# A change to a kernel

A Trainium2 kernel in raw Bass. Each change is traced through the code before it is run; then its result is given, and at the end why.

## The reference

~~~python
import numpy as np
import jax
import jax.numpy as jnp
def _softmax(x, axis=-1):
    return jax.nn.softmax(x, axis=axis)
def _gelu(x):
    return jax.nn.gelu(x, approximate=True)
def _silu(x):
    return jax.nn.silu(x)
def _sigmoid(x):
    return jax.nn.sigmoid(x)
def _layernorm(x, axis=-1, eps=1e-05):
    m = jnp.mean(x, axis=axis, keepdims=True)
    v = jnp.var(x, axis=axis, keepdims=True)
    return (x - m) / jnp.sqrt(v + eps)
def _scatter_add(tgt, idx, src, axis=0):
    return tgt.at[idx].add(src)
def _segment_sum(src, seg, n):
    return jax.ops.segment_sum(src, seg, n)
kernel_name = 'mk_gnn_preln_d2_gnn_r64_66c376'
def setup_inputs(seed: int=0):
    np.random.seed(seed)
    _w = jnp.asarray
    def _rec_inputs():
        import jax
        import jax.numpy as jnp
        _gk = jax.random.key(seed)
        x = -0.0001006 + 1 * jax.random.normal(jax.random.fold_in(_gk, 1), (100000, 48), jnp.float32)
        src = jax.random.randint(jax.random.fold_in(_gk, 2), (25000,), 0, 100000, jnp.int32)
        dst = jnp.minimum((100000 * jax.random.uniform(jax.random.fold_in(_gk, 3), (25000,)) ** 2.0).astype(jnp.int32), 99999)
        _o = jnp.argsort(dst, stable=True)
        src = src[_o]
        dst = dst[_o]
        edge_attr_32 = 0.000189758 + 1.00013 * jax.random.normal(jax.random.fold_in(_gk, 12), (25000, 32), jnp.float32)
        edge_weight = jax.random.uniform(jax.random.fold_in(_gk, 14), (25000,), jnp.float32, 0.0, 0.999998)
        return (x, src, dst, edge_attr_32, edge_weight)
    x, src, dst, edge_attr_32, edge_weight = _rec_inputs()
    def _L0_gnn_setup():
        import jax, jax.numpy as jnp
        import numpy as np
        N_NODES = 100000
        N_EDGES = 25000
        D_IN = 48
        D_OUT = 48
        key = jax.random.key(seed)
        k1, k2, k3, k4, k5 = jax.random.split(key, 5)
        x = jax.random.normal(k1, (N_NODES, D_IN), dtype=jnp.float32)
        init_range = np.sqrt(6.0 / (D_IN + D_OUT)).astype(np.float32)
        w = jax.random.uniform(k2, (D_IN, D_OUT), dtype=jnp.float32, minval=-init_range, maxval=init_range)
        b = jnp.zeros((D_OUT,), dtype=jnp.float32)
        edge_src = jax.random.randint(k3, (N_EDGES,), 0, N_NODES, dtype=jnp.int32)
        edge_dst = jax.random.randint(k4, (N_EDGES,), 0, N_NODES, dtype=jnp.int32)
        adj_vals = jax.random.uniform(k5, (N_EDGES,), dtype=jnp.float32)
        return {'x': x, 'w': w, 'b': b, 'edge_src': edge_src, 'edge_dst': edge_dst, 'adj_vals': adj_vals}
    _L0_gnn_all = _L0_gnn_setup()
    _L0_gnn_in = {k: v for k, v in _L0_gnn_all.items() if k in ('w', 'b')}
    del _L0_gnn_all
    def _L1_gnn_setup():
        import jax, jax.numpy as jnp
        import numpy as np
        N_NODES = 100000
        key = jax.random.key(seed)
        k1, k2, k3, k4, k5, k6 = jax.random.split(key, 6)
        node_dim, edge_dim, hidden = (48, 32, 128)
        E = 25000
        x = jax.random.normal(k1, (N_NODES, node_dim), dtype=jnp.float32)
        edge_index = jax.random.randint(k2, (2, E), 0, N_NODES, dtype=jnp.int64)
        edge_attr = jax.random.normal(k3, (E, edge_dim), dtype=jnp.float32)
        in_dim = 2 * node_dim + edge_dim
        s1 = 1.0 / np.sqrt(in_dim)
        s2 = 1.0 / np.sqrt(hidden)
        W1 = jax.random.uniform(k4, (in_dim, hidden), minval=-s1, maxval=s1, dtype=jnp.float32)
        b1 = jax.random.uniform(k5, (hidden,), minval=-s1, maxval=s1, dtype=jnp.float32)
        W2 = jax.random.uniform(k6, (hidden, node_dim), minval=-s2, maxval=s2, dtype=jnp.float32)
        b2 = jnp.zeros((node_dim,), dtype=jnp.float32)
        return {'x': x, 'edge_index': edge_index, 'edge_attr': edge_attr, 'W1': W1, 'b1': b1, 'W2': W2, 'b2': b2}
    _L1_gnn_all = _L1_gnn_setup()
    _L1_gnn_in = {k: v for k, v in _L1_gnn_all.items() if k in ('W1', 'b1', 'W2', 'b2')}
    del _L1_gnn_all
    return {'x': x, 'src': src, 'dst': dst, 'edge_attr_32': edge_attr_32, 'edge_weight': edge_weight, 'L0_gnn_w': _L0_gnn_in['w'], 'L0_gnn_b': _L0_gnn_in['b'], 'L1_gnn_W1': _L1_gnn_in['W1'], 'L1_gnn_b1': _L1_gnn_in['b1'], 'L1_gnn_W2': _L1_gnn_in['W2'], 'L1_gnn_b2': _L1_gnn_in['b2']}
def reference(x, src, dst, edge_attr_32, edge_weight, L0_gnn_w, L0_gnn_b, L1_gnn_W1, L1_gnn_b1, L1_gnn_W2, L1_gnn_b2):
    import jax
    import jax.numpy as jnp
    def _L0_gnn_ref(x, w, b, edge_src, edge_dst, adj_vals):
        import jax, jax.numpy as jnp
        import numpy as np
        N_NODES = 100000
        N_EDGES = 25000
        D_IN = 48
        D_OUT = 48
        xw = jnp.matmul(x, w)
        msgs = adj_vals[:, None] * xw[edge_src]
        agg = jax.ops.segment_sum(msgs, edge_dst, num_segments=N_NODES)
        return jax.nn.relu(agg + b)
    def _L1_gnn_ref(x, edge_index, edge_attr, W1, b1, W2, b2):
        import jax, jax.numpy as jnp
        import numpy as np
        N_NODES = 100000
        src, dst = (edge_index[0], edge_index[1])
        x_i = x[dst]
        x_j = x[src]
        tmp = jnp.concatenate([x_i, x_j, edge_attr], axis=1)
        h = jax.nn.relu(tmp @ W1 + b1)
        msg = h @ W2 + b2
        out = jax.ops.segment_sum(msg, dst, num_segments=N_NODES)
        return out
    edge_index = jnp.stack([src, dst])
    h = jnp.maximum(_layernorm(x, axis=-1), 0.0)
    x = x + _L0_gnn_ref(h, L0_gnn_w, L0_gnn_b, src, dst, edge_weight)
    h = jnp.maximum(_layernorm(x, axis=-1), 0.0)
    x = x + _L1_gnn_ref(h, edge_index, edge_attr_32, L1_gnn_W1, L1_gnn_b1, L1_gnn_W2, L1_gnn_b2)
    return x
_drawn_inputs = setup_inputs
def setup_inputs(seed=0):
    import zlib
    import numpy as np
    out = dict(_drawn_inputs(seed))
    spreads = {'L0_gnn_b': (0.0, 0.1), 'L1_gnn_b2': (0.0, 0.1)}
    factors = {'L1_gnn_b1': 4.336}
    for name, (base, spread) in spreads.items():
        noise = np.random.default_rng([zlib.crc32(name.encode()), seed]).standard_normal(out[name].shape)
        drawn = base * np.exp(spread * noise) if base else spread * noise
        out[name] = jnp.asarray(drawn.astype(out[name].dtype))
    for name, factor in factors.items():
        out[name] = (out[name] * factor).astype(out[name].dtype)
    return out
~~~

## The kernel

This version passes the check below.

~~~python
import concourse.bass as bass
from concourse import mybir
from contextlib import ExitStack
N, D, E = 100000, 48, 25000
DE, HID = 32, 128
P = 128
GT = 4
GE = GT * P
NG = -(-E // GE)
SLOTS = 4
AHEAD1, AHEAD2 = 28, 28
CHUNK = 28
ROWS = -(-N // (P * CHUNK)) * CHUNK
NPAD = ROWS * P
SPARE = GE
TABLE = NPAD + SPARE
NC = ROWS // CHUNK
BESIDE1, BESIDE2 = 2, 2
EPS = 1e-5
def gnn_kernel(nc, x, ids, dst_rows, ew, ea, w, b, w1, b1, w2, b2, out):
    f32, i32 = mybir.dt.float32, mybir.dt.int32
    ALU, ACT, AX = mybir.AluOpType, mybir.ActivationFunctionType, mybir.AxisListType
    assert ROWS % CHUNK == 0 and NC <= AHEAD1 < NG - 2 and NC <= AHEAD2 < NG - 2 and AHEAD1 % SLOTS == AHEAD2 % SLOTS == 0
    table = nc.dram_tensor("table", (TABLE, 2 * D), f32, kind="Internal").ap()
    table_parts = table.rearrange("n (k d) -> (n k) d", k=2)
    x_v = x.rearrange("(p r) d -> p (r d)", p=P)
    table_v = table[0:NPAD, :].rearrange("(p r) d -> p (r d)", p=P)
    table_spare = table[NPAD:TABLE, :].rearrange("(p r) d -> p (r d)", p=P)
    out_v = out[0:NPAD, :].rearrange("(p r) d -> p (r d)", p=P)
    out_spare = out[NPAD:TABLE, :].rearrange("(p r) d -> p (r d)", p=P)
    with ExitStack() as ctx:
        def sb(name, shape, dt=f32):
            return ctx.enter_context(nc.sbuf_tensor(name, shape, dt))
        def sem(name):
            return ctx.enter_context(nc.semaphore(name))
        def slot_sems(name):
            return [sem(f"{name}{s}") for s in range(SLOTS)]
        ident = sb("ident", [P, P])
        earlier = sb("earlier", [P, GE])
        spare_i = sb("spare_i", [P, GT], i32)
        spare = sb("spare", [P, GT])
        w_sb = sb("w_sb", [D + 1, D + 1])
        w1_sb = sb("w1_sb", [P, HID])
        w2_sb = sb("w2_sb", [HID, D])
        b1_sb = sb("b1_sb", [1, HID])
        ones = sb("ones", [1, P])
        b_sb = sb("b_sb", [P, D])
        b2_sb = sb("b2_sb", [P, D])
        eps = sb("eps", [P, 1])
        sum_row_all = sb("sum_row_all", [P, NG * GT], i32)
        row_all = sb("row_all", [P, NG * GT], i32)
        tot_all = sb("tot_all", [P, NG * GT * D])
        count_all = sb("count_all", [P, NG * GT])
        idx = sb("idx", [P, SLOTS, 2 * GT], i32)
        weight = sb("weight", [P, SLOTS, GT])
        dst_line = sb("dst_line", [1, SLOTS, GE], i32)
        dst_row = sb("dst_row", [P, SLOTS, GE], i32)
        dst_col = sb("dst_col", [P, SLOTS, GT])
        raw1 = sb("raw1", [P, SLOTS, GT, D])
        raw2 = sb("raw2", [P, SLOTS, GT, 2, 2 * D])
        x1 = sb("x1", [P, SLOTS, 2 * GT, D])
        cat = sb("cat", [P, SLOTS, GT, 2 * D + DE])
        same = sb("same", [P, 2, GT, GE])
        wh = sb("wh", [P, SLOTS, GT, D + 1])
        xc = sb("xc", [P, SLOTS, 2 * GT, D])
        sq = sb("sq", [P, SLOTS, 2 * GT, D])
        var = sb("var", [P, SLOTS, 2 * GT])
        std = sb("std", [P, SLOTS, 2 * GT])
        sumT = sb("sumT", [P, 2, GE])
        row = sb("row", [P, SLOTS * max(BESIDE1, BESIDE2), GT], i32)
        tot = sb("tot", [P, SLOTS * max(BESIDE1, BESIDE2), GT * D])
        scratch = sb("scratch", [P, GT, GE], mybir.dt.bfloat16)
        n_before = sb("n_before", [P, GT])
        offset = sb("offset", [P, GT])
        lead = sb("lead", [P, GT])
        row_f = sb("row_f", [P, GT])
        total = sb("total", [P, 2 * GT])
        rstd = sb("rstd", [P, 2 * GT])
        scale = sb("scale", [P, GT])
        bias2 = sb("bias2", [P, SLOTS, GT, D])
        catT = sb("catT", [P, GE])
        hid = sb("hid", [P, GT, HID])
        node_rows = sb("node_rows", [P, SLOTS, CHUNK, 2, D])
        x_rows = sb("x_rows", [P, SLOTS, CHUNK, D])
        zero = sb("zero", [P, SPARE // P * 2 * D])
        def bank(name):
            return ctx.enter_context(nc.psum_tensor(name, [P, GE], f32))
        ps_sum = [bank(f"ps_sum{s}") for s in range(2)]
        ps_out = [bank(f"ps_out{s}") for s in range(2)]
        ps_catT = bank("ps_catT")
        ps_hid = bank("ps_hid")
        masks, masks_ready, spare_ready = sem("masks"), sem("masks_ready"), sem("spare_ready")
        consts_loaded, w_loaded, bias_loaded = sem("consts_loaded"), sem("w_loaded"), sem("bias_loaded")
        consts_set, bias_filled = sem("consts_set"), sem("bias_filled")
        zero_ready, spare_stored = sem("zero_ready"), sem("spare_stored")
        vector_step = sem("vector_step")
        dst_spread = sem("dst_spread")
        pool_turns = sem("pool_turns")
        class Layer:
            def __init__(self, n):
                self.loaded = slot_sems(f"loaded{n}_")
                self.gathered = slot_sems(f"gathered{n}_")
                self.added = sem(f"added{n}")
                self.centred = sem(f"centred{n}")
                self.squared = sem(f"squared{n}")
                self.var_ready = sem(f"var_ready{n}")
                self.std_ready = sem(f"std_ready{n}")
                self.row_ready = sem(f"row_ready{n}")
                self.h_ready = sem(f"h_ready{n}")
                self.summed = sem(f"summed{n}")
                self.sumT_ready = sem(f"sumT_ready{n}")
                self.product = sem(f"product{n}")
                self.tot_ready = sem(f"tot_ready{n}")
                self.staged = sem(f"staged{n}")
        one, two = Layer(1), Layer(2)
        transposed, catT_ready = sem("transposed"), sem("catT_ready")
        hidden, hid_ready = sem("hidden"), sem("hid_ready")
        x_loaded, table_stored = slot_sems("x_loaded"), slot_sems("table_stored")
        x_placed = sem("x_placed")
        rows_loaded, out_stored = slot_sems("rows_loaded"), slot_sems("out_stored")
        out_ready = sem("out_ready")
        def wait(eng, s, value):
            if not isinstance(value, int) or value > 0:
                eng.wait_ge(s, value)
        def steps(eng, start, end, body, turn=SLOTS):
            first = min(end, (start // turn + 1) * turn)
            turns = max(0, end - first) // turn
            for k in range(start, first):
                body(k, k % turn, k // turn)
            if turns:
                with eng.Fori(first // turn, first // turn + turns) as i:
                    for s in range(turn):
                        body(i * turn + s, s, i)
            for k in range(first + turns * turn, end):
                body(k, k % turn, k // turn)
        def phases(eng, body, *flags, cut=0):
            cuts = sorted({0, cut, NG, *(c for f in flags for c in f)})
            for a, z in zip(cuts, cuts[1:]):
                on = [f[0] <= a < f[1] for f in flags]
                steps(eng, a, z, lambda k, s, n: body(k, s, n, *on))
        def begun(g, back=1):
            return not isinstance(g, int) or g >= back
        block = ctx.enter_context(nc.Block())
        @block.sync
        def _(sp):
            sp.dma_start(b_sb[:, :], b.partition_broadcast(P)).then_inc(bias_loaded, 16)
            def load_x(c, s, n):
                wait(sp, x_placed, c - SLOTS + 1)
                sp.dma_start(x_rows[:, s, :, :].rearrange("p r d -> p (r d)"), x_v[:, bass.ts(c, CHUNK * D)])\
                    .then_inc(x_loaded[s], 16)
            def load1(g, s, n, with_x):
                wait(sp, one.h_ready, g - SLOTS + 1)
                sp.dma_start(idx[:, s, :], ids[:, bass.ts(g, 2 * GT)]).then_inc(one.loaded[s], 16)
                if with_x:
                    sp.dma_start(dst_line[:, s, :], dst_rows[bass.ts(g, GE)].rearrange("(a n) -> a n", a=1)).then_inc(one.loaded[s], 16)
                else:
                    sp.dma_start(dst_row[:, s, :], dst_rows[bass.ts(g, GE)].partition_broadcast(P)).then_inc(one.loaded[s], 16)
                sp.dma_start(weight[:, s, :], ew[:, bass.ts(g, GT)]).then_inc(one.loaded[s], 16)
            def load_both(g, s, n, with_x=True):
                load1(g, s, n, with_x)
                if with_x:
                    load_x(g, s, n)
            for g in range(SLOTS):
                load_both(g, g, 0)
            sp.dma_start(b2_sb[:, :], b2.partition_broadcast(P)).then_inc(consts_loaded, 16)
            sp.dma_start(w1_sb[:, :], w1).then_inc(consts_loaded, 16)
            sp.dma_start(w2_sb[:, :], w2).then_inc(consts_loaded, 16)
            sp.dma_start(b1_sb[:, :], b1.rearrange("(a n) -> a n", a=1)).then_inc(consts_loaded, 16)
            sp.wait_ge(masks_ready, 1)
            sp.dma_start(w_sb[0:D, 0:D], w).then_inc(w_loaded, 16)
            steps(sp, SLOTS, NC, load_both)
            steps(sp, NC, NG, lambda g, s, n: load_both(g, s, n, False))
            def load2(g, s, n):
                wait(sp, two.h_ready, g - SLOTS + 1)
                wait(sp, transposed, g - SLOTS + 1)
                sp.dma_start(idx[:, s, :], ids[:, bass.ts(g, 2 * GT)]).then_inc(two.loaded[s], 16)
                sp.dma_start(dst_row[:, s, :], dst_rows[bass.ts(g, GE)].partition_broadcast(P)).then_inc(two.loaded[s], 16)
                sp.dma_start(cat[:, s, :, 2 * D:], ea[:, bass.ts(g, GT), :]).then_inc(two.loaded[s], 16)
            def load_rows(c, s, n):
                wait(sp, out_ready, c - SLOTS + 1)
                sp.dma_start(node_rows[:, s, :, :, :].rearrange("p r k d -> p (r k d)"),
                             table_v[:, bass.ts(c, CHUNK * 2 * D)]).then_inc(rows_loaded[s], 16)
            def load2_rows(g, s, n):
                load2(g, s, n)
                load_rows(g, s, n)
            sp.wait_ge(one.h_ready, NG)
            for g in range(SLOTS):
                load2(g, g, 0)
            sp.wait_ge(one.added, 16 * GT * NG)
            for g in range(SLOTS):
                load_rows(g, g, 0)
            steps(sp, SLOTS, NC, load2_rows)
            steps(sp, NC, NG, load2)
            sp.wait_ge(two.added, 16 * GT * NG)
            for s in range(SLOTS):
                sp.wait_ge(out_stored[s], 16 * len(range(s, NC, SLOTS)))
            sp.wait_ge(spare_stored, 32)
        @block.gpsimd
        def _(pool):
            nc.gpsimd.memset(ident[:, :], 0.0).then_inc(masks, 1)
            nc.gpsimd.memset(earlier[:, :], 1.0).then_inc(masks, 1)
            pool.wait_ge(masks, 2)
            nc.gpsimd.affine_select(out=ident[:, :], in_=ident[:, :], compare_op=ALU.not_equal, fill=1.0,
                                    base=0, pattern=[[-1, P]], channel_multiplier=1).then_inc(masks, 1)
            nc.gpsimd.affine_select(out=earlier[:, :], in_=earlier[:, :], compare_op=ALU.is_gt, fill=0.0,
                                    base=GE - P, pattern=[[-1, GE]], channel_multiplier=1).then_inc(masks, 1)
            pool.wait_ge(masks, 4)
            nc.gpsimd.tensor_copy(w_sb[:, :], ident[0:D + 1, 0:D + 1]).then_inc(masks_ready, 1)
            nc.gpsimd.iota(spare_i[:, :], pattern=[[P, GT]], base=NPAD, channel_multiplier=1).then_inc(spare_ready, 1)
            def gather(source, to, s, column, done):
                pool.indirect_dma_start(to, None, source, bass.IndirectOffsetOnAxis(ap=idx[:, s, column:column + 1], axis=0),
                                        bounds_check=NPAD - 1, oob_is_err=False).then_inc(done, 16)
            def gather1(g, s, n, tiles, spread=False):
                pool.wait_ge(one.loaded[s], 48 * (n + 1))
                pool.sem_inc(pool_turns, 1)
                for t in tiles:
                    gather(x, raw1[:, s, t, :], s, t, one.gathered[s])
                if spread:
                    nc.gpsimd.partition_broadcast(dst_row[:, s, :], dst_line[:, s, :]).then_inc(dst_spread, 1)
            def gather2(g, s, n, tiles, spread=False):
                pool.wait_ge(two.loaded[s], 48 * (n + 1))
                pool.sem_inc(pool_turns, 1)
                for t in tiles:
                    gather(table, raw2[:, s, t, 0, :], s, GT + t, two.gathered[s])
                    gather(table, raw2[:, s, t, 1, :], s, t, two.gathered[s])
            def add(to, layer, g, o):
                pool.wait_ge(layer.staged, g + 1)
                wait(pool, layer.added, g * (16 * GT))
                pool.sem_inc(pool_turns, 1)
                for t in range(GT):
                    pool.indirect_dma_start(to, bass.IndirectOffsetOnAxis(ap=row[:, o, t:t + 1], axis=0),
                                            tot[:, o, t * D:(t + 1) * D], None, compute_op=ALU.add).then_inc(layer.added, 16)
            def run_layer(to, layer, gather_group, ahead, beside, start_ready):
                steps(pool, 0, NC, lambda g, s, n: gather_group(g, s, n, range(GT), spread=True))
                steps(pool, NC, ahead, lambda g, s, n: gather_group(g, s, n, range(GT)))
                start_ready()
                def gather_and_add(k, s, n):
                    for q in range(beside):
                        gather_group(k, s, n, range(q * GT // beside, (q + 1) * GT // beside))
                        add(to, layer, k * beside + (q - beside * ahead), beside * s + q)
                steps(pool, ahead, NG, gather_and_add)
                steps(pool, beside * (NG - ahead), NG, lambda g, o, n: add(to, layer, g, o), turn=SLOTS * beside)
            def table_ready():
                for s in range(SLOTS):
                    pool.wait_ge(table_stored[s], 16 * len(range(s, NC, SLOTS)))
                pool.wait_ge(spare_stored, 32)
            def out_started():
                for s in range(SLOTS):
                    pool.wait_ge(out_stored[s], 16 * len(range(s, NC, SLOTS)))
            run_layer(table_parts, one, gather1, AHEAD1, BESIDE1, table_ready)
            pool.wait_ge(one.added, 16 * GT * NG)
            run_layer(out, two, gather2, AHEAD2, BESIDE2, out_started)
        @block.vector
        def _(dve):
            nc.vector.memset(ones[:, :], 1.0).then_inc(consts_set, 1)
            nc.vector.memset(eps[:, :], EPS).then_inc(consts_set, 1)
            nc.vector.memset(wh[:, :, :, D:D + 1], 1.0).then_inc(consts_set, 1)
            nc.vector.memset(zero[:, :], 0.0).then_inc(zero_ready, 1)
            dve.wait_ge(bias_loaded, 16)
            for s in range(SLOTS):
                nc.vector.tensor_copy(node_rows[:, s, :, 1, :], b_sb[:, :].unsqueeze(1).broadcast_to([P, CHUNK, D]))\
                    .then_inc(bias_filled, 1)
            dve.wait_ge(spare_ready, 1)
            nc.vector.tensor_copy(spare[:, :], spare_i[:, :]).then_inc(consts_set, 1)
            dve.wait_ge(consts_set, 4)
            dve.wait_ge(masks, 4)
            def over_features(a):
                return a.unsqueeze(2).broadcast_to([P, a.shape[1], D])
            def chain(base):
                count = [0]
                def passed(*instructions):
                    for instruction in instructions:
                        instruction.then_inc(vector_step, 1)
                    count[0] += len(instructions)
                    dve.wait_ge(vector_step, base + count[0])
                return passed, count
            def compare(s):
                for t in range(GT):
                    last = nc.vector.tensor_scalar(same[:, s % 2, t, :], dst_row[:, s, :], dst_col[:, s, t:t + 1], None, ALU.is_equal)
                return last
            def total_of(rows):
                return nc.vector.tensor_reduce(total[:, 0:rows.shape[1]], rows, AX.X, ALU.add)
            def centre(layer, s, rows):
                count = rows.shape[1]
                nc.vector.scalar_tensor_tensor(out=xc[:, s, 0:count, :], in0=over_features(total[:, 0:count]), scalar=-1.0 / D,
                                               in1=rows, op0=ALU.mult, op1=ALU.add).then_inc(layer.centred, 1)
            STEPS1 = 8
            def group1(g, s, n, spread):
                passed, count = chain(g * STEPS1)
                dve.wait_ge(one.loaded[s], 48 * (n + 1))
                own = nc.vector.tensor_copy(dst_col[:, s, :], idx[:, s, GT:2 * GT])
                dve.wait_ge(one.gathered[s], 16 * GT * (n + 1))
                passed(own, total_of(raw1[:, s, :, :]))
                centre(one, s, raw1[:, s, :, :])
                away = nc.vector.tensor_tensor(offset[:, :], dst_col[:, s, :], spare[:, :], ALU.subtract)
                if spread:
                    dve.wait_ge(dst_spread, g + 1)
                wait(dve, one.summed, g - 1)
                compare(s)
                for t in range(GT):
                    last = nc.vector.scalar_tensor_tensor(
                        out=scratch[:, t, 0:(t + 1) * P], in0=dst_row[:, s, 0:(t + 1) * P], scalar=dst_col[:, s, t:t + 1],
                        in1=earlier[:, GE - (t + 1) * P:GE], op0=ALU.is_equal, op1=ALU.mult, accum_out=n_before[:, t:t + 1])
                dve.wait_ge(one.squared, g + 1)
                nc.vector.tensor_reduce(var[:, s, 0:GT], sq[:, s, 0:GT, :], AX.X, ALU.add).then_inc(one.var_ready, 1)
                passed(away, last)
                first = nc.vector.scalar_tensor_tensor(out=lead[:, :], in0=n_before[:, :], scalar=0.0, in1=offset[:, :],
                                                       op0=ALU.is_equal, op1=ALU.mult)
                dve.wait_ge(one.std_ready, g + 1)
                passed(first, nc.vector.reciprocal(rstd[:, 0:GT], std[:, s, 0:GT]))
                passed(nc.vector.tensor_tensor(scale[:, :], rstd[:, 0:GT], weight[:, s, :], ALU.mult),
                       nc.vector.tensor_tensor(row_f[:, :], lead[:, :], spare[:, :], ALU.add))
                nc.vector.scalar_tensor_tensor(out=wh[:, s, :, 0:D], in0=xc[:, s, 0:GT, :], scalar=0.0,
                                               in1=over_features(scale[:, :]), op0=ALU.max, op1=ALU.mult).then_inc(one.h_ready, 1)
                nc.vector.tensor_copy(row_all[:, bass.ts(g, GT)], row_f[:, :])
                nc.vector.tensor_scalar(sum_row_all[:, bass.ts(g, GT)], row_f[:, :], 2.0, 1.0, ALU.mult, ALU.add)\
                    .then_inc(one.row_ready, 1)
                assert count[0] == STEPS1, count
            phases(dve, group1, (0, NC))
            dve.wait_ge(consts_loaded, 64)
            def total2(g, s, passed):
                passed(nc.vector.tensor_tensor(bias2[:, s, :, :], b2_sb[:, :].unsqueeze(1).broadcast_to([P, GT, D]),
                                             over_features(count_all[:, bass.ts(g, GT)]), ALU.mult))
                dve.wait_ge(two.product, g + 1)
                nc.vector.tensor_tensor(tot_all[:, bass.ts(g, GT * D)], ps_out[s % 2][:, 0:GT * D],
                                        bias2[:, s, :, :].rearrange("p t d -> p (t d)"), ALU.add).then_inc(two.tot_ready, 1)
            STEPS2 = 5
            def group2(g, s, n):
                passed, count = chain(g * STEPS2 + NG * STEPS1)
                dve.wait_ge(two.loaded[s], 48 * (n + 1))
                own = nc.vector.tensor_copy(dst_col[:, s, :], idx[:, s, GT:2 * GT])
                dve.wait_ge(two.gathered[s], 32 * GT * (n + 1))
                parts = raw2[:, s, :, :, :].rearrange("p t k d -> p (t k) d")
                passed(own, nc.vector.scalar_tensor_tensor(out=x1[:, s, :, :], in0=parts[:, :, D:2 * D], scalar=0.0,
                                                           in1=parts[:, :, 0:D], op0=ALU.max, op1=ALU.add))
                passed(total_of(x1[:, s, :, :]))
                centre(two, s, x1[:, s, :, :])
                wait(dve, two.summed, g - 1)
                compare(s)
                dve.wait_ge(two.squared, g + 1)
                nc.vector.tensor_reduce(var[:, s, :], sq[:, s, :, :], AX.X, ALU.add).then_inc(two.var_ready, 1)
                if begun(g, 2):
                    total2(g - 2, (s - 2) % SLOTS, passed)
                else:
                    passed(nc.vector.memset(scratch[:, 0, 0:1], 0.0))
                dve.wait_ge(two.std_ready, g + 1)
                passed(nc.vector.reciprocal(rstd[:, :], std[:, s, :]))
                for k in range(2):
                    scales = rstd[:, :].rearrange("p (t k) -> p k t", k=2)[:, k, :]
                    last = nc.vector.scalar_tensor_tensor(
                        out=cat[:, s, :, k * D:(k + 1) * D], in0=xc[:, s, :, :].rearrange("p (t k) d -> p k t d", k=2)[:, k, :, :],
                        scalar=0.0, in1=over_features(scales), op0=ALU.max, op1=ALU.mult)
                last.then_inc(two.h_ready, 1)
                assert count[0] == STEPS2, count
            def start_out(c, s, n):
                dve.wait_ge(rows_loaded[s], (n + 1) * 16)
                wait(dve, out_stored[s], n * 16)
                nc.vector.scalar_tensor_tensor(out=x_rows[:, s, :, :], in0=node_rows[:, s, :, 1, :], scalar=0.0,
                                               in1=node_rows[:, s, :, 0, :], op0=ALU.max, op1=ALU.add).then_inc(out_ready, 1)
            def group2_rows(g, s, n, with_rows):
                group2(g, s, n)
                if with_rows:
                    start_out(g, s, n)
            phases(dve, group2_rows, (0, NC))
            passed, _ = chain(NG * (STEPS1 + STEPS2))
            for g in (NG - 2, NG - 1):
                total2(g, g % SLOTS, passed)
        @block.scalar
        def _(act):
            act.wait_ge(zero_ready, 1)
            act.dma_start(out_spare, zero[:, 0:SPARE // P * D]).then_inc(spare_stored, 16)
            act.dma_start(table_spare, zero[:, :]).then_inc(spare_stored, 16)
            act.wait_ge(consts_set, 4)
            def square(layer, g, s, count):
                act.wait_ge(layer.centred, g + 1)
                nc.scalar.activation(sq[:, s, 0:count, :], xc[:, s, 0:count, :], ACT.Square).then_inc(layer.squared, 1)
            def root(layer, g, s, count):
                act.wait_ge(layer.var_ready, g + 1)
                nc.scalar.activation(std[:, s, 0:count], var[:, s, 0:count], ACT.Sqrt, scale=1.0 / D, bias=eps[:, :])\
                    .then_inc(layer.std_ready, 1)
            def sums(layer, g, s, height):
                act.wait_ge(layer.summed, g + 1)
                wait(act, layer.product, g - 1)
                nc.scalar.activation(sumT[0:height, s % 2, :], ps_sum[s % 2][0:height, :], ACT.Copy).then_inc(layer.sumT_ready, 1)
            def total1(g, s):
                act.wait_ge(one.product, g + 1)
                product = ps_out[s % 2][:, 0:GT * (D + 1)].rearrange("p (t d) -> p t d", t=GT)
                nc.scalar.activation(count_all[:, bass.ts(g, GT)], product[:, :, D], ACT.Copy)
                nc.scalar.activation(tot_all[:, bass.ts(g, GT * D)].rearrange("p (t d) -> p t d", t=GT), product[:, :, 0:D],
                                     ACT.Copy).then_inc(one.tot_ready, 1)
            def stage(layer, rows, g, o, places):
                act.wait_ge(layer.tot_ready, g + 1)
                act.wait_ge(one.row_ready, g + 1)
                wait(act, layer.added, (g - places + 1) * (16 * GT))
                nc.scalar.activation(row[:, o, :], rows[:, bass.ts(g, GT)], ACT.Copy)
                nc.scalar.activation(tot[:, o, :], tot_all[:, bass.ts(g, GT * D)], ACT.Copy).then_inc(layer.staged, 1)
            def stage_some(layer, rows, k, s, ahead, beside):
                for q in range(beside):
                    stage(layer, rows, k * beside + (q + beside * (2 - ahead)), beside * ((s + 2) % SLOTS) + q, SLOTS * beside)
            def stage_rest(layer, rows, ahead, beside):
                steps(act, beside * (NG + 2 - ahead), NG, lambda g, o, n: stage(layer, rows, g, o, SLOTS * beside),
                      turn=SLOTS * beside)
            def place_x(c, s, n):
                act.wait_ge(x_loaded[s], (n + 1) * 16)
                wait(act, table_stored[s], n * 16)
                nc.scalar.activation(node_rows[:, s, :, 0, :], x_rows[:, s, :, :], ACT.Copy).then_inc(x_placed, 1)
                act.wait_ge(x_placed, c + 1)
                act.dma_start(table_v[:, bass.ts(c, CHUNK * 2 * D)], node_rows[:, s, :, :, :].rearrange("p r k d -> p (r k d)"))\
                    .then_inc(table_stored[s], 16)
            def group1(g, s, n, with_x, with_stage):
                square(one, g, s, GT)
                root(one, g, s, GT)
                if with_x:
                    place_x(g, s, n)
                if begun(g):
                    sums(one, g - 1, (s - 1) % SLOTS, D + 1)
                if begun(g, 2):
                    total1(g - 2, (s - 2) % SLOTS)
                if with_stage:
                    stage_some(one, sum_row_all, g, s, AHEAD1, BESIDE1)
            act.wait_ge(bias_filled, SLOTS)
            phases(act, group1, (0, NC), (AHEAD1 - 2, NG), cut=AHEAD1)
            total1(NG - 2, (NG - 2) % SLOTS)
            sums(one, NG - 1, (NG - 1) % SLOTS, D + 1)
            total1(NG - 1, (NG - 1) % SLOTS)
            stage_rest(one, sum_row_all, AHEAD1, BESIDE1)
            def group2(g, s, n, with_rows, with_stage):
                square(two, g, s, 2 * GT)
                root(two, g, s, 2 * GT)
                act.wait_ge(transposed, g + 1)
                nc.scalar.activation(catT[:, :], ps_catT[:, :], ACT.Copy).then_inc(catT_ready, 1)
                if begun(g):
                    sums(two, g - 1, (s - 1) % SLOTS, P)
                act.wait_ge(hidden, g + 1)
                nc.scalar.activation(hid[:, :, :].rearrange("p t d -> p (t d)"), ps_hid[:, :], ACT.Relu).then_inc(hid_ready, 1)
                if with_rows:
                    store_out(g, s, n)
                if with_stage:
                    stage_some(two, row_all, g, s, AHEAD2, BESIDE2)
            def store_out(c, s, n):
                act.wait_ge(out_ready, c + 1)
                act.dma_start(out_v[:, bass.ts(c, CHUNK * D)], x_rows[:, s, :, :].rearrange("p r d -> p (r d)"))\
                    .then_inc(out_stored[s], 16)
            phases(act, group2, (0, NC), (AHEAD2 - 2, NG), cut=AHEAD2)
            sums(two, NG - 1, (NG - 1) % SLOTS, P)
            stage_rest(two, row_all, AHEAD2, BESIDE2)
        @block.tensor
        def _(pe):
            pe.wait_ge(masks, 4)
            pe.wait_ge(consts_set, 4)
            pe.wait_ge(consts_loaded, 64)
            pe.wait_ge(w_loaded, 16)
            def tile(t, width=P):
                return slice(t * width, (t + 1) * width)
            def node_sums(layer, g, s, left, height):
                for t in range(GT):
                    last = nc.tensor.matmul(ps_sum[s % 2][0:height, :], left[:, t, :], same[:, s % 2, t, :],
                                            start=t == 0, stop=t == GT - 1)
                last.then_inc(layer.summed, 1)
            def product(layer, g, s, right, height, width):
                pe.wait_ge(layer.sumT_ready, g + 1)
                wait(pe, layer.tot_ready, g - 1)
                for t in range(GT):
                    last = nc.tensor.matmul(ps_out[s % 2][:, tile(t, width)], sumT[0:height, s % 2, tile(t)], right,
                                            start=True, stop=True)
                last.then_inc(layer.product, 1)
            def group1(g, s, n):
                pe.wait_ge(one.h_ready, g + 1)
                node_sums(one, g, s, wh[:, s, :, :], D + 1)
                if begun(g):
                    product(one, g - 1, (s - 1) % SLOTS, w_sb[:, :], D + 1, D + 1)
            steps(pe, 0, NG, group1)
            product(one, NG - 1, (NG - 1) % SLOTS, w_sb[:, :], D + 1, D + 1)
            def group2(g, s, n):
                pe.wait_ge(two.h_ready, g + 1)
                for t in range(GT):
                    last = nc.tensor.transpose(ps_catT[:, tile(t)], cat[:, s, t, :], ident[:, :])
                last.then_inc(transposed, 1)
                pe.wait_ge(catT_ready, g + 1)
                for t in range(GT):
                    nc.tensor.matmul(ps_hid[:, tile(t)], catT[:, tile(t)], w1_sb[:, :], start=True, stop=False)
                    last = nc.tensor.matmul(ps_hid[:, tile(t)], ones[:, :], b1_sb[:, :], start=False, stop=True)
                last.then_inc(hidden, 1)
                if begun(g):
                    product(two, g - 1, (s - 1) % SLOTS, w2_sb[:, :], HID, D)
                pe.wait_ge(hid_ready, g + 1)
                node_sums(two, g, s, hid, P)
            steps(pe, 0, NG, group2)
            product(two, NG - 1, (NG - 1) % SLOTS, w2_sb[:, :], HID, D)
def kernel(x, src, dst, edge_attr_32, edge_weight, L0_gnn_w, L0_gnn_b, L1_gnn_W1, L1_gnn_b1, L1_gnn_W2, L1_gnn_b2):
    import numpy as np
    import concourse.bacc as bacc
    from concourse.bass_utils import run_bass_kernel_spmd
    pad = NG * GE - E
    def tiles(a, fill):
        a = np.asarray(a)
        a = np.concatenate([a, np.full((pad,) + a.shape[1:], fill, a.dtype)])
        return np.ascontiguousarray(a.reshape((NG * GT, P) + a.shape[1:]).swapaxes(0, 1))
    src_t, dst_t = (tiles(a, fill).reshape(P, NG, GT) for a, fill in ((src, 0), (dst, N)))
    arrays = {
        "x": np.concatenate([np.asarray(x), np.zeros((NPAD - N, D), np.float32)]),
        "ids": np.ascontiguousarray(np.stack([src_t, dst_t], 2)).reshape(P, NG * 2 * GT),
        "dst_rows": np.concatenate([np.asarray(dst), np.full(pad, N, np.asarray(dst).dtype)]),
        "ew": tiles(edge_weight, 0),
        "ea": tiles(edge_attr_32, 0),
        "w": np.asarray(L0_gnn_w), "b": np.asarray(L0_gnn_b),
        "w1": np.asarray(L1_gnn_W1), "b1": np.asarray(L1_gnn_b1),
        "w2": np.asarray(L1_gnn_W2), "b2": np.asarray(L1_gnn_b2),
    }
    nc = bacc.Bacc("TRN2", target_bir_lowering=False, num_devices=1)
    args = {k: nc.dram_tensor(f"in_{k}", a.shape, mybir.dt.from_np(a.dtype), kind="ExternalInput").ap()
            for k, a in arrays.items()}
    out = nc.dram_tensor("out_rows", (TABLE, D), mybir.dt.float32, kind="ExternalOutput").ap()
    gnn_kernel(nc, **args, out=out)
    r = run_bass_kernel_spmd(nc, [{f"in_{k}": a for k, a in arrays.items()}], core_ids=[0])
    return r.results[0]["out_rows"][:N]
~~~

## The check

Each version is built for the chip and then run in the instruction-level simulator with its race detector on. The run must end, and the outputs must be finite and agree with the reference within bounds. A version can fail by a data race, a semaphore race, a deadlock, NaN or inf, wrong values, a read of memory that it has not written, or a refusal by the build. The simulator fills memory that was never written with NaN and refuses most reads of bytes that still belong to an earlier tile.

## Change 1, to the kernel above

~~~diff
--- before.py
+++ after.py
@@ -8,22 +8,25 @@
 GE = GT * P
 NG = -(-E // GE)
 SLOTS = 4
-AHEAD1, AHEAD2 = 28, 28
+AHEAD1, AHEAD2 = 28, 32
 CHUNK = 28
 ROWS = -(-N // (P * CHUNK)) * CHUNK
 NPAD = ROWS * P
 SPARE = GE
 TABLE = NPAD + SPARE
 NC = ROWS // CHUNK
+NF = 28
+FILL = ROWS // NF
 BESIDE1, BESIDE2 = 2, 2
 EPS = 1e-5
 def gnn_kernel(nc, x, ids, dst_rows, ew, ea, w, b, w1, b1, w2, b2, out):
     f32, i32 = mybir.dt.float32, mybir.dt.int32
     ALU, ACT, AX = mybir.AluOpType, mybir.ActivationFunctionType, mybir.AxisListType
-    assert ROWS % CHUNK == 0 and NC <= AHEAD1 < NG - 2 and NC <= AHEAD2 < NG - 2 and AHEAD1 % SLOTS == AHEAD2 % SLOTS == 0
+    assert ROWS % NF == 0 and NF <= AHEAD1 < NG - 2 and  NC <= AHEAD2 < NG - 2 and AHEAD1 % SLOTS == AHEAD2 % SLOTS == 0
     table = nc.dram_tensor("table", (TABLE, 2 * D), f32, kind="Internal").ap()
     table_parts = table.rearrange("n (k d) -> (n k) d", k=2)
-    x_v = x.rearrange("(p r) d -> p (r d)", p=P)
+    x_v = x.rearrange("(p r) d -> p r d", p=P)
+    table_halves = table[0:NPAD, :].rearrange("(p r) (k d) -> p r k d", p=P, k=2)
     table_v = table[0:NPAD, :].rearrange("(p r) d -> p (r d)", p=P)
     table_spare = table[NPAD:TABLE, :].rearrange("(p r) d -> p (r d)", p=P)
     out_v = out[0:NPAD, :].rearrange("(p r) d -> p (r d)", p=P)
@@ -82,6 +85,7 @@
         hid = sb("hid", [P, GT, HID])
         node_rows = sb("node_rows", [P, SLOTS, CHUNK, 2, D])
         x_rows = sb("x_rows", [P, SLOTS, CHUNK, D])
+        bias_rows = node_rows[:, 0, :, :, :].rearrange("p r k d -> p (r k) d")[:, 0:FILL, :]
         zero = sb("zero", [P, SPARE // P * 2 * D])
         def bank(name):
             return ctx.enter_context(nc.psum_tensor(name, [P, GE], f32))
@@ -115,8 +119,7 @@
         one, two = Layer(1), Layer(2)
         transposed, catT_ready = sem("transposed"), sem("catT_ready")
         hidden, hid_ready = sem("hidden"), sem("hid_ready")
-        x_loaded, table_stored = slot_sems("x_loaded"), slot_sems("table_stored")
-        x_placed = sem("x_placed")
+        sums_begun, x_copied = sem("sums_begun"), sem("x_copied")
         rows_loaded, out_stored = slot_sems("rows_loaded"), slot_sems("out_stored")
         out_ready = sem("out_ready")
         def wait(eng, s, value):
@@ -144,32 +147,24 @@
         @block.sync
         def _(sp):
             sp.dma_start(b_sb[:, :], b.partition_broadcast(P)).then_inc(bias_loaded, 16)
-            def load_x(c, s, n):
-                wait(sp, x_placed, c - SLOTS + 1)
-                sp.dma_start(x_rows[:, s, :, :].rearrange("p r d -> p (r d)"), x_v[:, bass.ts(c, CHUNK * D)])\
-                    .then_inc(x_loaded[s], 16)
-            def load1(g, s, n, with_x):
+            def load1(g, s, n, for_spread=True):
                 wait(sp, one.h_ready, g - SLOTS + 1)
                 sp.dma_start(idx[:, s, :], ids[:, bass.ts(g, 2 * GT)]).then_inc(one.loaded[s], 16)
-                if with_x:
+                if for_spread:
                     sp.dma_start(dst_line[:, s, :], dst_rows[bass.ts(g, GE)].rearrange("(a n) -> a n", a=1)).then_inc(one.loaded[s], 16)
                 else:
                     sp.dma_start(dst_row[:, s, :], dst_rows[bass.ts(g, GE)].partition_broadcast(P)).then_inc(one.loaded[s], 16)
                 sp.dma_start(weight[:, s, :], ew[:, bass.ts(g, GT)]).then_inc(one.loaded[s], 16)
-            def load_both(g, s, n, with_x=True):
-                load1(g, s, n, with_x)
-                if with_x:
-                    load_x(g, s, n)
             for g in range(SLOTS):
-                load_both(g, g, 0)
+                load1(g, g, 0)
             sp.dma_start(b2_sb[:, :], b2.partition_broadcast(P)).then_inc(consts_loaded, 16)
             sp.dma_start(w1_sb[:, :], w1).then_inc(consts_loaded, 16)
             sp.dma_start(w2_sb[:, :], w2).then_inc(consts_loaded, 16)
             sp.dma_start(b1_sb[:, :], b1.rearrange("(a n) -> a n", a=1)).then_inc(consts_loaded, 16)
             sp.wait_ge(masks_ready, 1)
             sp.dma_start(w_sb[0:D, 0:D], w).then_inc(w_loaded, 16)
-            steps(sp, SLOTS, NC, load_both)
-            steps(sp, NC, NG, lambda g, s, n: load_both(g, s, n, False))
+            steps(sp, SLOTS, NF, load1)
+            steps(sp, NF, NG, lambda g, s, n: load1(g, s, n, False))
             def load2(g, s, n):
                 wait(sp, two.h_ready, g - SLOTS + 1)
                 wait(sp, transposed, g - SLOTS + 1)
@@ -186,6 +181,7 @@
             sp.wait_ge(one.h_ready, NG)
             for g in range(SLOTS):
                 load2(g, g, 0)
+            sp.wait_ge(x_copied, 16 * NC)
             sp.wait_ge(one.added, 16 * GT * NG)
             for g in range(SLOTS):
                 load_rows(g, g, 0)
@@ -217,7 +213,7 @@
                     gather(x, raw1[:, s, t, :], s, t, one.gathered[s])
                 if spread:
                     nc.gpsimd.partition_broadcast(dst_row[:, s, :], dst_line[:, s, :]).then_inc(dst_spread, 1)
-            def gather2(g, s, n, tiles, spread=False):
+            def gather2(g, s, n, tiles):
                 pool.wait_ge(two.loaded[s], 48 * (n + 1))
                 pool.sem_inc(pool_turns, 1)
                 for t in tiles:
@@ -230,9 +226,9 @@
                 for t in range(GT):
                     pool.indirect_dma_start(to, bass.IndirectOffsetOnAxis(ap=row[:, o, t:t + 1], axis=0),
                                             tot[:, o, t * D:(t + 1) * D], None, compute_op=ALU.add).then_inc(layer.added, 16)
-            def run_layer(to, layer, gather_group, ahead, beside, start_ready):
-                steps(pool, 0, NC, lambda g, s, n: gather_group(g, s, n, range(GT), spread=True))
-                steps(pool, NC, ahead, lambda g, s, n: gather_group(g, s, n, range(GT)))
+            def run_layer(to, layer, gather_group, spread, ahead, beside, start_ready):
+                steps(pool, 0, spread, lambda g, s, n: gather_group(g, s, n, range(GT), spread=True))
+                steps(pool, spread, ahead, lambda g, s, n: gather_group(g, s, n, range(GT)))
                 start_ready()
                 def gather_and_add(k, s, n):
                     for q in range(beside):
@@ -241,15 +237,15 @@
                 steps(pool, ahead, NG, gather_and_add)
                 steps(pool, beside * (NG - ahead), NG, lambda g, o, n: add(to, layer, g, o), turn=SLOTS * beside)
             def table_ready():
-                for s in range(SLOTS):
-                    pool.wait_ge(table_stored[s], 16 * len(range(s, NC, SLOTS)))
+                pool.wait_ge(sums_begun, 16 * NF)
                 pool.wait_ge(spare_stored, 32)
             def out_started():
                 for s in range(SLOTS):
                     pool.wait_ge(out_stored[s], 16 * len(range(s, NC, SLOTS)))
-            run_layer(table_parts, one, gather1, AHEAD1, BESIDE1, table_ready)
+            run_layer(table_parts, one, gather1, NF, AHEAD1, BESIDE1, table_ready)
             pool.wait_ge(one.added, 16 * GT * NG)
-            run_layer(out, two, gather2, AHEAD2, BESIDE2, out_started)
+            pool.wait_ge(x_copied, 16 * NC)
+            run_layer(out, two, gather2, 0, AHEAD2, BESIDE2, out_started)
         @block.vector
         def _(dve):
             nc.vector.memset(ones[:, :], 1.0).then_inc(consts_set, 1)
@@ -257,9 +253,7 @@
             nc.vector.memset(wh[:, :, :, D:D + 1], 1.0).then_inc(consts_set, 1)
             nc.vector.memset(zero[:, :], 0.0).then_inc(zero_ready, 1)
             dve.wait_ge(bias_loaded, 16)
-            for s in range(SLOTS):
-                nc.vector.tensor_copy(node_rows[:, s, :, 1, :], b_sb[:, :].unsqueeze(1).broadcast_to([P, CHUNK, D]))\
-                    .then_inc(bias_filled, 1)
+            nc.vector.tensor_copy(bias_rows, b_sb[:, :].unsqueeze(1).broadcast_to([P, FILL, D])).then_inc(bias_filled, 1)
             dve.wait_ge(spare_ready, 1)
             nc.vector.tensor_copy(spare[:, :], spare_i[:, :]).then_inc(consts_set, 1)
             dve.wait_ge(consts_set, 4)
@@ -316,7 +310,7 @@
                 nc.vector.tensor_scalar(sum_row_all[:, bass.ts(g, GT)], row_f[:, :], 2.0, 1.0, ALU.mult, ALU.add)\
                     .then_inc(one.row_ready, 1)
                 assert count[0] == STEPS1, count
-            phases(dve, group1, (0, NC))
+            phases(dve, group1, (0, NF))
             dve.wait_ge(consts_loaded, 64)
             def total2(g, s, passed):
                 passed(nc.vector.tensor_tensor(bias2[:, s, :, :], b2_sb[:, :].unsqueeze(1).broadcast_to([P, GT, D]),
@@ -400,26 +394,28 @@
             def stage_rest(layer, rows, ahead, beside):
                 steps(act, beside * (NG + 2 - ahead), NG, lambda g, o, n: stage(layer, rows, g, o, SLOTS * beside),
                       turn=SLOTS * beside)
-            def place_x(c, s, n):
-                act.wait_ge(x_loaded[s], (n + 1) * 16)
-                wait(act, table_stored[s], n * 16)
-                nc.scalar.activation(node_rows[:, s, :, 0, :], x_rows[:, s, :, :], ACT.Copy).then_inc(x_placed, 1)
-                act.wait_ge(x_placed, c + 1)
-                act.dma_start(table_v[:, bass.ts(c, CHUNK * 2 * D)], node_rows[:, s, :, :, :].rearrange("p r k d -> p (r k d)"))\
-                    .then_inc(table_stored[s], 16)
-            def group1(g, s, n, with_x, with_stage):
+            COPY_FROM = AHEAD1
+            def begin_sums(c):
+                act.dma_start(table_halves[:, bass.ts(c, FILL), 1, :], bias_rows).then_inc(sums_begun, 16)
+            def copy_x(c):
+                act.dma_start(table_halves[:, bass.ts(c, CHUNK), 0, :], x_v[:, bass.ts(c, CHUNK), :]).then_inc(x_copied, 16)
+            def group1(g, s, n, with_sums, with_x, with_stage):
                 square(one, g, s, GT)
                 root(one, g, s, GT)
+                if with_sums:
+                    begin_sums(g)
                 if with_x:
-                    place_x(g, s, n)
+                    copy_x(g * 2 - COPY_FROM * 2)
                 if begun(g):
                     sums(one, g - 1, (s - 1) % SLOTS, D + 1)
                 if begun(g, 2):
                     total1(g - 2, (s - 2) % SLOTS)
+                if with_x:
+                    copy_x(g * 2 - COPY_FROM * 2 + 1)
                 if with_stage:
                     stage_some(one, sum_row_all, g, s, AHEAD1, BESIDE1)
-            act.wait_ge(bias_filled, SLOTS)
-            phases(act, group1, (0, NC), (AHEAD1 - 2, NG), cut=AHEAD1)
+            act.wait_ge(bias_filled, 1)
+            phases(act, group1, (0, NF), (COPY_FROM, COPY_FROM + NC // 2), (AHEAD1 - 2, NG), cut=AHEAD1)
             total1(NG - 2, (NG - 2) % SLOTS)
             sums(one, NG - 1, (NG - 1) % SLOTS, D + 1)
             total1(NG - 1, (NG - 1) % SLOTS)
~~~

### Trace

**Step 1. The hunks in order.**
- Constants: `AHEAD2` goes from 28 to 32; `NF = 28` and `FILL = ROWS // NF` are new. The assert now tests `NF`.
- Views: `x_v` becomes 3-D, and `table_halves` is `[p, r, k, d]` over the first NPAD table rows.
- `bias_rows` aliases part of `node_rows` slot 0.
- Semaphores: `x_loaded`, `table_stored` and `x_placed` go; `sums_begun` and `x_copied` come.
- sync: `load_x` and `load_both` go; `load1` splits at NF; a wait on `x_copied` is added before `load_rows`.
- gpsimd: `gather2` loses `spread`; `run_layer` takes a count; `table_ready` waits on `sums_begun`; layer two also waits on `x_copied`.
- vector: one bias fill replaces four; `phases` uses NF.
- scalar: `place_x` is replaced by `begin_sums` (SBUF to DRAM) and `copy_x` (DRAM to DRAM).

**Step 2. Numbers.** NG = 49. ROWS = 28·28 = 784, NPAD = 100352, NC = 28, FILL = 28. The assert reads 784 % 28 = 0, 28 <= 28 < 47, 28 <= 32 < 47, and both AHEADs are 0 mod 4. It holds.

**Step 3. Is `bias_rows` a legal view, written before it is read?** Slot 0 is `[P, 28, 2, 48]`; r steps 96 elements and k steps 48, so `(r k)` merges to 56 rows of 48, and 0:28 gives `[P, 28, 48]`. The source `b_sb[:, :].unsqueeze(1).broadcast_to([P, FILL, D])` has the same shape, and `bias_loaded` is awaited first. VectorE increments `bias_filled` once, and ScalarE runs `act.wait_ge(bias_filled, 1)` before any `begin_sums`. That is ordered.

**Step 4. Which table bytes are written?** `phases` on ScalarE has flags (0,28), (28,42), (26,49), so the cuts are 0, 26, 28, 42, 49. The flags arrive in the order `with_sums, with_x, with_stage`, matching the signature.
- `begin_sums(c)` for c = 0..27 covers r = 28c..28c+27, the last ending at 783, in half k = 1.
- `copy_x`: g = 28 gives c = 0 and 1; g = 35 gives 14 and 15; g = 41 gives 26 and 27. That is 28 chunks, each once, in half k = 0.
- In 28..42 the steps are 28–31 unrolled, a Fori over i = 8, 9 for 32–39, then 40 and 41. No chunk is lost.

Both halves of all NPAD rows are therefore filled. The host pads `x` to NPAD rows, so no source lies out of bounds. Bias sits at k = 1, where `sum_row_all` (2·row+1) points, as the old `node_rows[..., 1, :]` layout did.

**Step 5. Are the new DMA operands legal?** `begin_sums` pairs `[128, 28, 48]` with `[128, 28, 48]`. `copy_x` pairs the strided destination with a source of the same shape, both DRAM. Neither casts, accumulates or transposes, so a ScalarE queue may issue them. Each destination run is 192 bytes: 128·28 = 3584 runs over 16 engines is 224 each, far below the 65,535 limit that the Trainium skill gives in its page "DMA: Bandwidth & Descriptors". Both sides of `copy_x` carry a loop-dependent offset; nothing printed forbids it.

**Step 6. Can the adds of layer one race with these writes?** Pool's first `add` follows `table_ready`, which waits `sums_begun` >= 16·28 = 448, the sum of all 28 DMAs. Only the full total is awaited, so partial completions cannot satisfy it. All of half k = 1 has landed by then, and `spare_stored` >= 32 covers the spare rows.

`copy_x` does run beside the adds: ScalarE issues it at g = 28..41 while Pool scatters from k = 28 on. Do bytes overlap? An add targets `table_parts` row 2·row+1, bytes 192..383 of a 384-byte table row; `copy_x` writes bytes 0..191. They are disjoint. The warning about accumulating DMAs concerns "the same bytes". Only a detector taking whole spans of a strided write would object; the printed code does not decide that.

**Step 7. Do later readers of the table wait for everything?** Layer-two gathers come after `pool.wait_ge(one.added, 16 * GT * NG)` and `pool.wait_ge(x_copied, 16 * NC)`. `load_rows` on sync follows the same two waits. `sums_begun` is covered through `one.added`, since the adds were issued after it. All three writers are ordered before both readers.

**Step 8. Reuse of `node_rows` slot 0 and `x_rows`.** `load_rows(0)` overwrites `bias_rows`. Its readers, the `begin_sums` DMAs, completed before any add, and sync awaits all adds. `x_rows` is now first written by `start_out` and read by `store_out` after `out_ready`; the reuse wait `wait(dve, out_stored[s], n * 16)` stands. The removed `x_placed` and `table_stored` waits guarded only the removed staging.

**Step 9. Could layer one hang?** The 448th `sums_begun` needs ScalarE group 27 past `root`, hence VectorE `var_ready` 28 and gathers 0..27. Pool issues those 28 before `table_ready`. ScalarE at g = 26, 27 stages groups 0..3, whose `added` value is negative and skipped. Group 8 is staged at k = 30 and needs one add, given by Pool at k = 28. No cycle appears. The `copy_x` calls add no wait.

**Step 10. `AHEAD2 = 32` in layer two.** With `spread` 0, `steps(pool, 0, 0, ...)` runs nothing, so `gather2` never receives `spread`; `steps(0, 32)` issues 32 groups.
- ScalarE k = 30, s = 2: groups 0, 1 at o = 0, 1. Pool k = 32, s = 0: groups 0, 1 at o = 0, 1. They match.
- ScalarE k = 48 stages 36, 37, and `stage_rest` starts at 2·19 = 38 with o = 6. Pool k = 48 adds 32, 33, and its rest starts at 34 with o = 2. Both continue correctly.
- ScalarE k = 34 stages 8, 9 and needs adds 0 and 1, done at Pool k = 32, whose gather needs only `h_ready` 29.
- `out_started` needs `out_stored` through c = 27, issued in ScalarE group 27, before any staging.

In the Fori from k = 36 the group is at least 12, so the wait value stays positive. No deadlock here.

**Step 11. The spread split in layer one.** sync loads `dst_line` for g < 28, Pool broadcasts for g < 28, and VectorE waits `dst_spread` for g < 28. All use NF consistently; from 28 on, the direct load of `dst_row` takes over. `loaded` still rises 48 per turn.

**Step 12. Weighing.** No certain fault was found. The riskiest new access is `copy_x` into `table` while accumulating scatters run in the same rows; it is closed by the byte split between index 0 in `copy_x` and the odd rows of `sum_row_all`, with `x_copied` awaited by both readers. The remaining doubt is how finely overlap is judged there. The forecast is a pass.

Verdict before the run: it passes the check (chance of passing: 82 in 100).

### Result

The version passed the check.

## Why change 1 passed

A near version produced NaN or inf:

~~~text
NonfiniteError: table has 172032 nan elements, 50%
~~~

From that version to this one (the hunks that bear on the fault; 10 others are left out):

~~~diff
--- before.py
+++ after.py
@@ -21,11 +23,11 @@
     f32, i32 = mybir.dt.float32, mybir.dt.int32
     ALU, ACT, AX = mybir.AluOpType, mybir.ActivationFunctionType, mybir.AxisListType
-    assert ROWS % CHUNK == 0 and NC <= AHEAD1 < NG - 2 and NC <= AHEAD2 < NG - 2 and AHEAD1 % SLOTS == AHEAD2 % SLOTS == 0
+    assert ROWS % NF == 0 and NF <= AHEAD1 < NG - 2 and  NC <= AHEAD2 < NG - 2 and AHEAD1 % SLOTS == AHEAD2 % SLOTS == 0
     table = nc.dram_tensor("table", (TABLE, 2 * D), f32, kind="Internal").ap()
     table_parts = table.rearrange("n (k d) -> (n k) d", k=2)
-    x_v = x.rearrange("(p r) d -> p (r d)", p=P)
+    x_v = x.rearrange("(p r) d -> p r d", p=P)
+    table_halves = table[0:NPAD, :].rearrange("(p r) (k d) -> p r k d", p=P, k=2)
     table_v = table[0:NPAD, :].rearrange("(p r) d -> p (r d)", p=P)
     table_spare = table[NPAD:TABLE, :].rearrange("(p r) d -> p (r d)", p=P)
-    table_h = table[0:NPAD, :].rearrange("(p r) (k d) -> p r k d", p=P, k=2)
     out_v = out[0:NPAD, :].rearrange("(p r) d -> p (r d)", p=P)
     out_spare = out[NPAD:TABLE, :].rearrange("(p r) d -> p (r d)", p=P)
@@ -188,4 +182,5 @@
             for g in range(SLOTS):
                 load2(g, g, 0)
+            sp.wait_ge(x_copied, 16 * NC)
             sp.wait_ge(one.added, 16 * GT * NG)
             for g in range(SLOTS):
@@ -243,13 +238,13 @@
                 steps(pool, beside * (NG - ahead), NG, lambda g, o, n: add(to, layer, g, o), turn=SLOTS * beside)
             def table_ready():
-                for s in range(SLOTS):
-                    pool.wait_ge(table_stored[s], 16 * len(range(s, NC, SLOTS)))
+                pool.wait_ge(sums_begun, 16 * NF)
                 pool.wait_ge(spare_stored, 32)
             def out_started():
                 for s in range(SLOTS):
                     pool.wait_ge(out_stored[s], 16 * len(range(s, NC, SLOTS)))
-            run_layer(table_parts, one, gather1, AHEAD1, BESIDE1, table_ready)
+            run_layer(table_parts, one, gather1, NF, AHEAD1, BESIDE1, table_ready)
             pool.wait_ge(one.added, 16 * GT * NG)
-            run_layer(out, two, gather2, AHEAD2, BESIDE2, out_started)
+            pool.wait_ge(x_copied, 16 * NC)
+            run_layer(out, two, gather2, 0, AHEAD2, BESIDE2, out_started)
         @block.vector
         def _(dve):
@@ -402,24 +395,26 @@
                 steps(act, beside * (NG + 2 - ahead), NG, lambda g, o, n: stage(layer, rows, g, o, SLOTS * beside),
                       turn=SLOTS * beside)
-            def place_x(c, s, n):
-                act.wait_ge(x_loaded[s], (n + 1) * 16)
-                wait(act, table_stored[s], n * 16)
-                nc.scalar.activation(node_rows[:, s, :, 0, :], x_rows[:, s, :, :], ACT.Copy).then_inc(x_placed, 1)
-                act.wait_ge(x_placed, c + 1)
-                act.dma_start(table_h[:, bass.ts(c, CHUNK), 1, :], node_rows[:, s, :, 1, :])\
-                    .then_inc(table_stored[s], 16)
-            def group1(g, s, n, with_x, with_stage):
+            COPY_FROM = AHEAD1
+            def begin_sums(c):
+                act.dma_start(table_halves[:, bass.ts(c, FILL), 1, :], bias_rows).then_inc(sums_begun, 16)
+            def copy_x(c):
+                act.dma_start(table_halves[:, bass.ts(c, CHUNK), 0, :], x_v[:, bass.ts(c, CHUNK), :]).then_inc(x_copied, 16)
+            def group1(g, s, n, with_sums, with_x, with_stage):
                 square(one, g, s, GT)
                 root(one, g, s, GT)
+                if with_sums:
+                    begin_sums(g)
                 if with_x:
-                    place_x(g, s, n)
+                    copy_x(g * 2 - COPY_FROM * 2)
                 if begun(g):
                     sums(one, g - 1, (s - 1) % SLOTS, D + 1)
                 if begun(g, 2):
                     total1(g - 2, (s - 2) % SLOTS)
+                if with_x:
+                    copy_x(g * 2 - COPY_FROM * 2 + 1)
                 if with_stage:
                     stage_some(one, sum_row_all, g, s, AHEAD1, BESIDE1)
-            act.wait_ge(bias_filled, SLOTS)
-            phases(act, group1, (0, NC), (AHEAD1 - 2, NG), cut=AHEAD1)
+            act.wait_ge(bias_filled, 1)
+            phases(act, group1, (0, NF), (COPY_FROM, COPY_FROM + NC // 2), (AHEAD1 - 2, NG), cut=AHEAD1)
             total1(NG - 2, (NG - 2) % SLOTS)
             sums(one, NG - 1, (NG - 1) % SLOTS, D + 1)
~~~

The easiest break is table half k = 0, index 0 of each row, which holds x. Rule, from the check: memory never written is NaN. In this version `copy_x` stores `x_v` straight into `table_halves[:, bass.ts(c, CHUNK), 0, :]`; g = 28..41 with two calls each gives c = 0..27, all 784 rows per partition. `sp.wait_ge(x_copied, 16 * NC)` and `pool.wait_ge(x_copied, 16 * NC)` hold both readers for 448, the total of all 28 DMAs.

The near version still copied x into `node_rows[:, s, :, 0, :]`, but its only chunk store was `table_h[:, bass.ts(c, CHUNK), 1, :]` from `node_rows[:, s, :, 1, :]`. Half 0 of the node rows was never written. One chunk read by `load_rows` is 128·28·96 = 344064 elements; half is 172032, exactly the message's count and its 50%. The reader is therefore likely `load_rows`; the message does not name it. In the original kernel the store through `table_v` moved both halves.

Adds beside `copy_x` stay apart in bytes: `sum_row_all` is 2·row + 1, so they touch bytes 192..383 of a row and the copy bytes 0..191. `begin_sums` fills half 1 before any add, by `pool.wait_ge(sums_begun, 16 * NF)`.

The trace in hindsight. The forecast was right. Step 4 decided it, counting both halves and all 28 chunks; steps 6 and 7 added the ordering. Step 8 is false where it says the removed waits "guarded only the removed staging": `table_stored` also held Pool's first adds in `table_ready`. That duty passed to `sums_begun`, as step 6 itself shows, and the layer-two readers now also wait for `x_copied`. Step 10 is inexact where it says that the gather at Pool k = 32 "needs only `h_ready` 29": `load2` also waits for `transposed` 29, which needs nothing from ScalarE beyond group 28, so its finding of no deadlock there stands. The doubt in step 6 about a detector that takes whole spans of a strided write is settled for this simulator by the pass; a chip run is not run.

To carry over. When one whole-row store is split into separate stores per half, check that each half has a writer over every chunk, and that each later reader of whole rows is ordered after the full count of both, by its own wait or through another, as `sums_begun` is covered through `one.added` here.
